# A change to a kernel

A Trainium2 kernel in raw Bass. Each change is traced through the code before it is run; then its result is given, and at the end why.

## The inputs

From the reference program:

~~~python
kernel_name = 'mk_metaformer_d2_conv_nchw1024_r4_d5f992'
~~~

The reference program's inputs, by name, type and shape:

~~~text
x: float32 [4, 256, 24, 24]
L0_conv_global_token: float32 [1, 1, 64]
L0_conv_in_proj_w: float32 [256, 64]
L0_conv_conv_w: float32 [128, 4]
L0_conv_conv_b: float32 [128]
L0_conv_x_proj_w: float32 [36, 128]
L0_conv_dt_proj_w: float32 [128, 4]
L0_conv_dt_proj_b: float32 [128]
L0_conv_A_log: float32 [128, 16]
L0_conv_D: float32 [128]
L0_conv_out_proj_w: float32 [64, 128]
L0_ffn_gate_w: float32 [8, 256]
L0_ffn_w1: float32 [8, 1024, 256]
L0_ffn_w2: float32 [8, 256, 1024]
L1_conv_global_token: float32 [1, 1, 64]
L1_conv_in_proj_w: float32 [256, 64]
L1_conv_conv_w: float32 [128, 4]
L1_conv_conv_b: float32 [128]
L1_conv_x_proj_w: float32 [36, 128]
L1_conv_dt_proj_w: float32 [128, 4]
L1_conv_dt_proj_b: float32 [128]
L1_conv_A_log: float32 [128, 16]
L1_conv_D: float32 [128]
L1_conv_out_proj_w: float32 [64, 128]
L1_ffn_gate_w: float32 [8, 256]
L1_ffn_w13_weight: float32 [8, 1024, 256]
L1_ffn_w2_weight: float32 [8, 256, 512]
~~~

## The kernel

This version passes the check below. Parts that the changes do not touch are left out, as marked.

~~~python
from contextlib import ExitStack, contextmanager
import concourse.bass as bass
from concourse import mybir
F32 = mybir.dt.float32
BF16 = mybir.dt.bfloat16
U32 = mybir.dt.uint32
ALU = mybir.AluOpType
ACT = mybir.ActivationFunctionType
AX = mybir.AxisListType.X
P = 128
BATCH, SIDE = 4, 24
PIX = SIDE * SIDE
TOK = BATCH * PIX
ROWS = 4
PT = ROWS * SIDE
T = 4 * PT
NT = TOK // PT
TPB = PIX // PT
N = 16
TAPS = 4
E = 8
# ... lines 22 to 27 left out
CN = 4
# ... lines 29 to 31 left out
BC = 96
# ... lines 33 to 38 left out
PACKW = _at
@contextmanager
def semaphores(nc):
    made = []
    def new(name):
        made.append(nc.alloc_semaphore(name))
        return made[-1]
    yield new
    nc.clear_and_free_semaphores(made)
    nc.all_engine_barrier()
def wait(eng, sem, count):
    if isinstance(count, int) and count <= 0:
        return
    eng.wait_ge(sem, count)
# ... lines 53 to 57 left out
def layer_norm(nc, m, L, eps, tok=None, loads=()):
    X, ps, ones = m["X"], m["ps"], m["ones_c"]
    seq = tok is not None
    NB = 2 * BATCH if seq else 6
    W = TOK // NB
# ... lines 63 to 68 left out
    def rows(v):
# ... lines 70 to 72 left out
    with ExitStack() as ctx:
        new = ctx.enter_context(semaphores(nc))
        sem = {k: new(f"{L}_{k}") for k in ("mean", "cent", "sq", "var", "ln", "rstd", "norm")}
        sq = ctx.enter_context(nc.sbuf_tensor(f"{L}_sq", [P, 2, 2, W], F32))
        rs = ctx.enter_context(nc.sbuf_tensor(f"{L}_rs", [P, 2, 2, W], F32))
        block = ctx.enter_context(nc.Block())
        @block.sync
        def _(sp):
            for dst, src, s in loads:
                sp.dma_start(dst, src).then_inc(s, 16)
        @block.tensor
        def _(pe):
            for q in range(NB + 1):
                if q < NB:
                    wait(pe, sem["cent"], q - 1)
                    for i in range(2):
                        mm = nc.tensor.matmul(ps[:, q % 2, 0:W], ones[:], X[:, i, q * W:(q + 1) * W],
                                              start=(i == 0), stop=(i == 1))
                    mm.then_inc(sem["mean"], 1)
                if q > 0:
                    b = q - 1
                    pe.wait_ge(sem["sq"], 2 * b + 2)
                    wait(pe, sem["ln"], b - 1)
                    for i in range(2):
                        mm = nc.tensor.matmul(ps[:, 2 + b % 2, 0:W], ones[:], sq[:, b % 2, i, :],
                                              start=(i == 0), stop=(i == 1))
                    mm.then_inc(sem["var"], 1)
        @block.vector
        def _(dve):
            if seq:
                dve.wait_ge(loads[0][2], 16)
                for b in range(BATCH):
                    nc.vector.memset(m["Xn"][:, b * IMG:b * IMG + 1], 0.0)
                    nc.vector.tensor_copy(m["Xn"][:, b * IMG + 1:b * IMG + PAD], tok)
            for q in range(NB + 1):
                if q < NB:
                    dve.wait_ge(sem["mean"], q + 1)
                    nc.vector.tensor_tensor(block_of(q), X[:, :, q * W:(q + 1) * W].rearrange(
                        "p i (h w) -> p i h w", w=IN), both(ps[:, q % 2, 0:W]), ALU.subtract
                        ).then_inc(sem["cent"], 1)
                if q > 0:
                    b = q - 1
                    dve.wait_ge(sem["rstd"], b + 1)
                    nc.vector.tensor_tensor(block_of(b), block_of(b), both(rs[:, b % 2, 0, :]), ALU.mult
                                            ).then_inc(sem["norm"], 1)
        @block.scalar
        def _(act):
            nc.scalar.preload_act_table_set(EXP_LN)
            for q in range(NB + 1):
                if q < NB:
                    act.wait_ge(sem["cent"], q + 1)
                    wait(act, sem["var"], q - 1)
                    for i in range(2):
                        nc.scalar.activation(rows(sq[:, q % 2, i, :]), block_of(q)[:, i], ACT.Square
                                             ).then_inc(sem["sq"], 1)
                if q > 0:
                    b = q - 1
                    act.wait_ge(sem["var"], b + 1)
                    wait(act, sem["norm"], b - 1)
                    nc.scalar.activation(rs[:, b % 2, 1, :], ps[:, 2 + b % 2, 0:W], ACT.Ln, bias=eps
                                         ).then_inc(sem["ln"], 1)
                    act.wait_ge(sem["ln"], b + 1)
                    nc.scalar.activation(rs[:, b % 2, 0, :], rs[:, b % 2, 1, :], ACT.Exp, scale=-0.5
                                         ).then_inc(sem["rstd"], 1)
def softplus_steps(nc, act, pool, sem, s, ps, bias, u, dt, w, k):
    def absolute():
        nc.scalar.activation(s["a"], ps, ACT.Abs, bias=bias).then_inc(sem["abs"], 1)
    def relu():
        nc.scalar.activation(s["r"], ps, ACT.Relu, bias=bias).then_inc(sem["relu"], 1)
# ... lines 142 to 152 left out
    def lost():
        pool.wait_ge(sem["g"], k + 1)
        nc.gpsimd.tensor_tensor(s["a"], s["e"], s["g"], ALU.subtract).then_inc(sem["sum"], 1)
    def add_log():
        pool.wait_ge(sem["l"], k + 1)
        pool.wait_ge(sem["sum"], 3 * k + 1)
        nc.gpsimd.tensor_tensor(s["e"], s["a"], s["l"], ALU.add).then_inc(sem["sum"], 1)
    def add_relu():
        pool.wait_ge(sem["relu"], k + 1)
        pool.wait_ge(sem["sum"], 3 * k + 2)
        nc.gpsimd.tensor_tensor(dt, s["e"], s["r"], ALU.add).then_inc(sem["sum"], 1)
    def times_u():
        pool.wait_ge(sem["sum"], 3 * k + 3)
        nc.gpsimd.tensor_tensor(w, dt, u, ALU.mult).then_inc(sem["w"], 1)
    return (absolute, relu, decayed, plus_one, minus_one, log), (lost, add_log, add_relu, times_u)
def mamba(nc, m, L, wp):
    X, Xn, ps, ident = m["X"], m["Xn"], m["ps"], m["ident"]
    def par(name, rows=P):
# ... lines 171 to 174 left out
    FOLDS = ((0, 1, 0), (1, 1, 1), (2, 0, 0), (3, 0, 1), (4, 0, 2))
    with ExitStack() as ctx:
        new = ctx.enter_context(semaphores(nc))
        def sb(name, shape, dt=F32):
            return ctx.enter_context(nc.sbuf_tensor(f"{L}_{name}", shape, dt))
        sem = {k: new(f"{L}_{k}") for k in
               "u_in z_in u zs xp abs relu e f g l sum w hi r1 mid parts b dbu da scan carry hc y yz out res".split()}
        tsem = {k: new(f"{L}_tok_{k}") for k in ("abs", "relu", "e", "f", "g", "l", "sum", "w")}
# ... lines 183 to 194 left out
        sp = {k: sb("sp_" + k, [P, T]) for k in "arefgl"}
# ... lines 196 to 218 left out
        block = ctx.enter_context(nc.Block())
        @block.tensor
        def _(pe):
            def u_in(t, img, which):
                if 0 in which:
                    wait(pe, sem["relu"], t)
                for k in which:
                    g, j, back = FOLDS[k]
                    mm = nc.tensor.matmul(ua_ps[:, j * (T // 2):(j + 1) * (T // 2)], fold[:, g, :],
                                          column(t, img, back), start=(k in (0, 2)), stop=(k in (1, 4)))
                if 4 in which:
                    mm.then_inc(sem["u_in"], 1)
            def z_in(t, img):
# ... lines 232 to 234 left out
                for j in range(2):
                    mm = nc.tensor.matmul(zb_ps[:, j * (T // 2):(j + 1) * (T // 2)], w_z[:, j, :],
                                          column(t, img, 0), start=True, stop=True)
                mm.then_inc(sem["z_in"], 1)
            def project_bc(t, r):
                pe.wait_ge(sem["u"], t + 1)
                wait(pe, sem["zs"], max(t, 1) if isinstance(t, int) else t)
                nc.tensor.matmul(zb_ps[0:BC, :], par("bc"), u[:, r, :], start=True, stop=True).then_inc(sem["xp"], 1)
# ... lines 243 to 259 left out
            def project_out(t):
                pe.wait_ge(sem["yz"], t + 1)
                for j in range(2):
                    mm = nc.tensor.matmul(zb_ps[:, 0:T // 2], w_out[:, j, :], js(yz[:])[:, j, :],
                                          start=(j == 0), stop=(j == 1))
                mm.then_inc(sem["out"], 1)
# ... lines 266 to 315 left out
        def _(act):
            def steps(t, r):
                return softplus_steps(nc, act, None, sem, {k: v[:] for k, v in sp.items()}, ua_ps, par("dt_b"),
# ... lines 319 to 329 left out
            def b_high(t):
                act.wait_ge(sem["xp"], 2 * t + 1)
                wait(act, sem["r1"], t)
                nc.scalar.copy(hi[0:BC, :], zb_ps[0:BC, :]).then_inc(sem["hi"], 1)
            def b_mid(t):
                act.wait_ge(sem["r1"], t + 1)
                wait(act, sem["parts"], t)
                nc.scalar.copy(mid[0:BC, :], r1[0:BC, :]).then_inc(sem["mid"], 1)
# ... lines 338 to 342 left out
            def decay(t, r, n):
                g = t * N + n
                if n == 0:
                    act.wait_ge(sem["sum"], 3 * t + 3)
# ... lines 347 to 354 left out
            nc.scalar.copy(w_dt[:], bank(0, P)).then_inc(s_tok, 1)
# ... lines 356 to 366 left out
            of_tok = softplus_steps(nc, act, None, tsem, {k: tok[:, 2 + q:3 + q] for q, k in enumerate("arefgl")},
# ... lines 368 to 377 left out
            def tile(t, r, more):
                for n in range(N):
                    decay(t, r, n)
                    if not more:
                        continue
                    if n == A0:
                        b_high(t + 1)
                    if n == A0 + 1:
                        dt_head(t + 1, 1 - r)
                        steps(t + 1, r)[2]()
                    if n == A0 + 2:
                        b_mid(t + 1)
                        steps(t + 1, r)[3]()
                    if n == A0 + 3:
                        steps(t + 1, r)[4]()
                    if n == A1:
                        nc.scalar.preload_act_table_set(LN)
                        steps(t + 1, r)[5]()
                        nc.scalar.preload_act_table_set(SILU)
                        if more == 2:
                            silu_u(t + 2, r)
                        silu_z(t + 1, 1 - r)
                        nc.scalar.preload_act_table_set(EXP_LN)
# ... lines 401 to 406 left out
        def _(dve):
# ... lines 408 to 420 left out
            def times_b(t, r, n):
# ... lines 422 to 426 left out
                nc.vector.tensor_tensor(dbu[:, n % NDBU, :], w[:, r, :], b_ps(n), ALU.mult).then_inc(sem["dbu"], 1)
# ... lines 428 to 436 left out
            def gate(t, r):
# ... lines 438 to 440 left out
                nc.vector.tensor_tensor(yz[:], zs[:, r, :], y_ps[r], ALU.mult).then_inc(sem["yz"], 1)
# ... lines 442 to 448 left out
            nc.vector.tensor_scalar(diagD[:], ident[:], par("D"), None, ALU.mult).then_inc(s_fold, 1)
            dve.wait_ge(s_tok, 4)
            nc.vector.tensor_scalar(ubc[:], m["ones"][:], tok[:, 0:1], None, ALU.mult).then_inc(s_tok, 1)
# ... lines 452 to 456 left out
            nc.vector.tensor_scalar(carry[:, 0, :], bank(5, N), tok[:, 9:10], None, ALU.mult).then_inc(s_tok, 1)
            dve.wait_ge(s_tok, 8)
            def tile(t, r, p, slot, last):
                for n in range(N):
                    if n + 1 < N:
                        times_b(t, r, n + 1)
                    elif not last:
                        times_b(t + 1, 1 - r, 0)
                    scan(t, n, slot)
                    if n == D_GATE and not (isinstance(t, int) and t == 0):
                        gate(t - 1, 1 - r)
                    if n == D_SPLIT and not last:
                        split_one(t + 1, 1 - r, p + 1)
                    if n == D_SPLIT + 2 and not last:
                        split_two(t + 1, 1 - r)
                    if n == D_RES and not (isinstance(t, int) and t == 0):
                        residual(t - 1)
# ... lines 474 to 485 left out
        def _(pool):
            def steps(t, r):
                return softplus_steps(nc, None, pool, sem, {k: v[:] for k, v in sp.items()}, None, None,
# ... lines 489 to 499 left out
            for step in softplus_steps(nc, None, pool, tsem, {k: tok[:, 2 + q:3 + q] for q, k in enumerate("arefgl")},
                                       None, None, tok[:, 0:1], tok[:, 8:9], tok[:, 9:10], 0)[1]:
                step()
            def tile(t, r, p, last):
                for n in range(N):
                    times_c(t, r, p, n)
                    if not last:
                        if n == P0:
                            steps(t + 1, 1 - r)[0]()
                        if n == P1:
                            steps(t + 1, 1 - r)[1]()
                        if n == P1 + 1:
                            wait(pool, sem["da"], t * N)
                            steps(t + 1, 1 - r)[2]()
                        if n == P1 + 2:
                            wait(pool, sem["dbu"], t * N)
                            steps(t + 1, 1 - r)[3]()
# ... lines 517 to 521 left out
        def _(sp_):
            def count(v):
                return v if isinstance(v, int) else sp_.to_reg(v)
            def spread_c(t, r, p):
                spread, stored, split = count(16 * p), count(16 * (p + 1)), count(t + 1)
                used = [count((t - 2) * N + (k + 1) * CN) for k in range(N // CN)]
                sp_.wait_ge(sem["r1"], split)
                for k in range(N // CN):
                    wait(sp_, s_cld[r][k], spread)
                sp_.dma_start(c_rows[r], r1[N:2 * N, :]).then_inc(s_cst[r], 16)
                sp_.wait_ge(s_cst[r], stored)
                for k in range(N // CN):
                    wait(sp_, sem["hc"], used[k])
                    src = c_rows[r, k * CN:(k + 1) * CN, :].rearrange("n t -> (n t)").unsqueeze(0).to_broadcast([P, CN * T])
                    sp_.dma_start(crep[:, r, k * CN:(k + 1) * CN, :].rearrange("p n t -> p (n t)"), src
                                  ).then_inc(s_cld[r][k], 16)
            def pair(p):
                spread_c(2 * p, 0, p)
                spread_c(2 * p + 1, 1, p)
            tile_pairs(sp_, pair)
TS = 128
KT = (2 * TOK + E * (TS - 1)) // TS
NQ = TOK // P
D = 256
KD = (KT + 1) // 2
class Chain:
    def __init__(self, eng, sem):
        self.eng, self.sem, self.n = eng, sem, 0
    def __call__(self, ins):
        self.n += 1
        ins.then_inc(self.sem, 1)
        self.eng.wait_ge(self.sem, self.n)
def route(nc, m, L, gate, grouped):
    ps, iota = m["ps"], m["iota"]
    Xn = m["Xn"][:, 0:2 * TOK].rearrange("p (q i t) -> p q i t", i=2, t=P)
    rows = m["Xn"][:, 0:2 * TOK].rearrange("p (q d) -> p q d", d=D)
    with ExitStack() as ctx:
        new = ctx.enter_context(semaphores(nc))
# ... lines 560 to 567 stand in the diff
        one = sb("one", [P, 4, NQ])
        cnt = sb("cnt", [P, 4, E])
# ... lines 570 to 575 stand in the diff
            return v.unsqueeze(2).to_broadcast([P, NQ, E])
        def per_expert(v):
            return v.unsqueeze(1).to_broadcast([P, NQ, E])
        flat = "p q e -> p (q e)"
        @block.tensor
        def _(pe):
            for q in range(NQ):
                for i in range(2):
                    mm = nc.tensor.matmul(ps[:, 0, q * E:(q + 1) * E], Xn[:, q, i, :],
                                          gate[:, i * E:(i + 1) * E], start=(i == 0), stop=(i == 1))
            mm.then_inc(sem["logit"], 1)
            for q in range(NQ):
                b = 1 + q % 4
                wait(pe, sem["rows_d"] if q % 2 else sem["rows_a"], (q - 4) // 2 + 1 if q >= 4 else 0)
                for i in range(2):
                    mm = nc.tensor.transpose(ps[:, b, i * P:(i + 1) * P], Xn[:, q, i, :], m["ident"][:])
                mm.then_inc(sem["turned"], 1)
            pe.wait_ge(sem["marks"], 1)
# ... lines 594 to 599 stand in the diff
                act.wait_ge(sem["turned"], q + 1)
                nc.scalar.copy(rows[:, q, :], ps[:, 1 + q % 4, 0:D]).then_inc(sem["rows_a"], 1)
            act.wait_ge(sem["ask_e"], 1)
            if grouped:
                nc.scalar.activation(sc[:], sc[:], ACT.Exp).then_inc(sem["expo"], 1)
            else:
                nc.scalar.activation(one[:, 1, :], one[:, 0, :], ACT.Exp).then_inc(sem["expo"], 1)
        @block.vector
        def _(dve):
            link = Chain(dve, sem["chain"])
            for q in range(1, NQ, 2):
                dve.wait_ge(sem["turned"], q + 1)
                nc.vector.tensor_copy(rows[:, q, :], ps[:, 1 + q % 4, 0:D]).then_inc(sem["rows_d"], 1)
            dve.wait_ge(sem["logit"], 1)
            link(nc.vector.tensor_copy(lg[:].rearrange(flat), ps[:, 0, 0:NQ * E]))
            def top(values):
                for q in range(NQ):
                    ins = nc.vector.max(mx[:, q, :], values[:, q, :])
# ... lines 618 to 622 left out
            if not grouped:
                top(lg)
                nc.vector.tensor_tensor(one[:, 0, :], mx[:, :, 1], mx[:, :, 0], ALU.subtract).then_inc(sem["ask_e"], 1)
                dve.wait_ge(sem["expo"], 1)
# ... lines 627 to 629 left out
            else:
                link(nc.vector.tensor_reduce(one[:, 0, :], lg[:], AX, ALU.max))
                nc.vector.tensor_tensor(sc[:], lg[:], per_token(one[:, 0, :]), ALU.subtract).then_inc(sem["ask_e"], 1)
                dve.wait_ge(sem["expo"], 1)
# ... lines 634 to 662 left out
            nc.vector.tensor_tensor(mp[:], tmp[:], ma[:], ALU.subtract).then_inc(sem["marks"], 1)
            dve.wait_ge(sem["rank"], 1)
            K = TOK // TS
            link(nc.vector.tensor_copy(cnt[:, 0, :], ps[:, 6, 0:E]))
            link(nc.vector.tensor_scalar(steps[:, 0:K], iota[:, 0:K], float(TS), None, ALU.mult))
            link(nc.vector.tensor_tensor(big[:, 0:E * K].rearrange("p (e k) -> p e k", e=E),
                                         cnt[:, 0, :].unsqueeze(2).to_broadcast([P, E, K]),
                                         steps[:, 0:K].unsqueeze(1).to_broadcast([P, E, K]), ALU.is_gt))
            link(nc.vector.tensor_reduce(cnt[:, 1, :], big[:, 0:E * K].rearrange("p (e k) -> p e k", e=E), AX, ALU.add))
            link(nc.vector.tensor_tensor_scan(cnt[:, 2, :], m["ones"][:, 0:E], cnt[:, 1, :], 0.0, ALU.mult, ALU.add))
            link(nc.vector.tensor_tensor(cnt[:, 3, :], cnt[:, 2, :], cnt[:, 1, :], ALU.subtract))
            link(nc.vector.tensor_scalar(cnt[:, 3, :], cnt[:, 3, :], float(TS), None, ALU.mult))
            link(nc.vector.tensor_tensor(big[:].rearrange("p (k e) -> p k e", e=E),
                                         cnt[:, 2, :].unsqueeze(1).to_broadcast([P, 2 * KD, E]),
                                         iota[:, 0:2 * KD].unsqueeze(2).to_broadcast([P, 2 * KD, E]), ALU.is_le))
            link(nc.vector.tensor_reduce(tef[:], big[:].rearrange("p (k e) -> p k e", e=E), AX, ALU.add))
            link(nc.vector.tensor_scalar(tef[:], tef[:], float(E - 1), None, ALU.min))
            link(nc.vector.tensor_copy(m["tile_e"][:], tef[:]))
            link(nc.vector.tensor_tensor(sc[:], ps[:, 5, 0:NQ * E].rearrange("p (q e) -> p q e", e=E),
                                         per_expert(cnt[:, 3, :]), ALU.add))
# ... lines 683 to 702 stand in the diff
    HB = FB // 2 if gated else FB
    BF = 4
    NBH = FB // BF
    NBK = 2 * NBH
    AB = 1 if gated else NBH
    with ExitStack() as ctx:
        new = ctx.enter_context(semaphores(nc))
        def sb(name, shape, dt=F32):
            return ctx.enter_context(nc.sbuf_tensor(f"{L}_{name}", shape, dt))
        def sems(name, n=2):
# ... lines 713 to 727 stand in the diff
        def loop(eng, body):
            body(0, 0)
            body(1, 1)
            with eng.Fori(1, (KD - 1) // 2) as p:
                body(2 * p, 0)
                body(2 * p + 1, 1)
            for k in range(2 * ((KD - 1) // 2), KD):
# ... lines 735 to 753 stand in the diff
            for k in range(2 * ((KD - 3) // 2), KD):
                if k + 2 < KD:
# ... lines 756 to 768 stand in the diff
                mm.then_inc(sem["turned"], 1)
            def body(k, r):
                e = [pe.value_load(m["tile_e"][0:1, bass.ds(2 * k + h, 1)], min_val=0, max_val=E - 1)
                     for h in range(tiles(k))]
                pe.wait_ge(sem["xt"], k + 1)
                for h in range(tiles(k)):
                    pe.wait_ge(sem["staged"], 2 * k + h + 1)
                    for b in range(NBH):
                        if gated:
                            wait(pe, sem["up" if b else "act"], (k - 1) * 2 + h + 1)
                        else:
                            wait(pe, sem["act"], (k - 1) * NBK + h * NBH + b + 1)
                        for f in range(BF * b, BF * (b + 1)):
                            for i in range(2):
                                mm = nc.tensor.matmul(
                                    ps[:, h * NBH + b, (f % BF) * TS:(f % BF + 1) * TS],
                                    w1_t[:, h, i, f * P:(f + 1) * P],
                                    xT[:, r, i, h, :], start=(i == 0), stop=(i == 1))
                        mm.then_inc(sem["hid"], 1)
                if not (isinstance(k, int) and k == KD - 1):
                    turn(k + 1, 1 - r)
                wait(pe, sem["yev"], k)
                for h in range(tiles(k)):
                    if gated:
                        pe.wait_ge(sem["up"], 2 * k + h + 1)
                    else:
                        pe.wait_ge(sem["act"], k * NBK + (h + 1) * NBH)
                    for f in range(HB):
                        mm = nc.tensor.matmul(ps[:, 7, h * D:(h + 1) * D], hT[:, r, h, f, :],
                                              w2[:, bass.ds(e[h], 1), f, :].rearrange("p e d -> p (e d)"),
                                              start=(f == 0), stop=(f == HB - 1))
                mm.then_inc(sem["out"], 1)
# ... lines 801 to 805 left out
        def _(act):
            def body(k, r):
                wait(act, sem["out"], k - 1)
                for h in range(tiles(k)):
                    for b in range(AB):
                        act.wait_ge(sem["hid"], k * NBK + h * NBH + b + 1)
                        dst = (gl if gated else hT)[:, r, h, BF * b:BF * (b + 1), :].rearrange("p b t -> p (b t)")
                        nc.scalar.activation(dst, ps[:, h * NBH + b, :], ACT.Silu if gated else ACT.Gelu
                                             ).then_inc(sem["act"], 1)
            loop(act, body)
        @block.vector
        def _(dve):
            def move_x(k, r):
                dve.wait_ge(sem["turned"], k + 1)
                wait(dve, sem["hid"], (k - 1) * NBK)
                nc.vector.tensor_copy(xT[:, r].rearrange("p i h t -> p (i h t)"), ps[:, 6, :]
                                      ).then_inc(sem["xt"], 1)
            def stage(k, h):
                e = dve.value_load(m["tile_e"][0:1, bass.ds(2 * k + h, 1)], min_val=0, max_val=E - 1)
                wait(dve, sem["hid"], (k - 1) * NBK + (h + 1) * NBH)
                nc.vector.tensor_copy(w1_t[:, h].rearrange("p i f -> p (i f)"),
                                      w1[:, bass.ds(e, 1)].rearrange("p e i f -> p (e i f)")).then_inc(sem["staged"], 1)
            def body(k, r):
                n = tiles(k)
                more = tiles(k + 1) if not (isinstance(k, int) and k == KD - 1) else 0
                for h in range(2):
                    if gated and h < n:
                        dve.wait_ge(sem["hid"], k * NBK + h * NBH + 2)
                        dve.wait_ge(sem["act"], 2 * k + h + 1)
                        if h == 0:
                            wait(dve, sem["out"], k - 1)
                        nc.vector.tensor_tensor(hT[:, r, h].rearrange("p b t -> p (b t)"),
                                                gl[:, r, h].rearrange("p b t -> p (b t)"),
                                                ps[:, h * NBH + 1, :], ALU.mult).then_inc(sem["up"], 1)
                    if h < more:
                        stage(k + 1, h)
                if more:
# ... lines 843 to 849 stand in the diff
            for s in loaded[0::2]:
                dve.wait_ge(s, 16)
            for h in range(2):
                stage(0, h)
            loop(dve, body)
def combine(nc, m, L):
    X, ps = m["X"], m["ps"]
    NB = 4
    with ExitStack() as ctx:
        new = ctx.enter_context(semaphores(nc))
        got = ctx.enter_context(nc.sbuf_tensor(f"{L}_got", [P, NB, 2, D], F32))
        mix = ctx.enter_context(nc.sbuf_tensor(f"{L}_mix", [P, NB, 2, D], F32))
# ... lines 862 to 880 stand in the diff
        @block.vector
        def _(dve):
            for q in range(NQ + 1):
                if q < NQ:
                    dve.wait_ge(sem["scaled"], q + 1)
                    wait(dve, sem["turned"], q - NB + 1)
                    nc.vector.scalar_tensor_tensor(out=mix[:, q % NB, 1, :], in0=got[:, q % NB, 1, :],
                                                   scalar=m["p01"][:, 1, q:q + 1], in1=mix[:, q % NB, 0, :],
                                                   op0=ALU.mult, op1=ALU.add).then_inc(sem["mixed"], 1)
                if q > 0:
                    b = q - 1
                    dve.wait_ge(sem["turned"], b + 1)
                    x = X[:, :, b * P:(b + 1) * P]
                    nc.vector.tensor_tensor(x, x, ps[:, b % 4, 0:D].rearrange("p (i t) -> p i t", i=2), ALU.add
                                            ).then_inc(sem["added"], 1)
        @block.tensor
        def _(pe):
            for q in range(NQ):
                pe.wait_ge(sem["mixed"], q + 1)
                wait(pe, sem["added"], q - 3)
                for i in range(2):
                    mm = nc.tensor.transpose(ps[:, q % 4, i * P:(i + 1) * P], mix[:, q % NB, 1, i * P:(i + 1) * P],
                                             m["ident"][:])
                mm.then_inc(sem["turned"], 1)
def program(nc, inputs, out):
    with ExitStack() as ctx:
        def sb(name, shape, dt=F32):
            return ctx.enter_context(nc.sbuf_tensor(name, shape, dt))
        m = {
            "ps": ctx.enter_context(nc.psum_tensor("ps", [P, 8, 512], F32)),
            "X": sb("X", [P, 2, TOK]),
            "Xn": sb("Xn", [P, BATCH * IMG]),
            "ident": sb("ident", [P, P]),
            "ones": sb("ones", [P, P]),
            "ones_c": sb("ones_c", [P, P]),
# ... lines 916 to 966 stand in the diff
                    nc.sbuf_tensor(f"L{layer}_w2", [P, E, HB, D], F32) as w2:
                loaded = [new(f"L{layer}_w{k}") for k in range(2 * E)]
                loads = [(w1[:, e].rearrange("p i f -> p (i f)"), inputs[f"up{layer}"][e], loaded[2 * e]) for e in range(E)] \
                    + [(w2[:, e].rearrange("p b d -> p (b d)"), inputs[f"down{layer}"][e], loaded[2 * e + 1]) for e in range(E)]
                layer_norm(nc, m, f"L{layer}t", 1e-5, loads=loads)
                route(nc, m, f"L{layer}r", gates[:, layer, :], gated)
                experts(nc, m, f"L{layer}e", w1, w2, loaded, F, gated)
            combine(nc, m, f"L{layer}s")
        with nc.Block() as block:
            @block.sync
            def _(eng):
                eng.dma_start(out, m["X"][:]).then_inc(s_out, 16)
                eng.wait_ge(s_out, 16)
def pack(np, g):
    a = np.zeros((P, PACKW), np.float32)
    def put(name, v, r0=0, c0=0):
        a[r0:r0 + v.shape[0], PACK[name][0] + c0:PACK[name][0] + c0 + v.shape[1]] = v
# ... lines 984 to 997 left out
    put("dt_b", g("dt_proj_b").reshape(P, 1))
    put("D", g("D").reshape(P, 1))
    put("A", g("A_log"))
    return a
def host_arrays(np, inputs):
    x = np.asarray(inputs["x"]).reshape(BATCH, 64, 2, 2, PIX)
    arrays = {"x": np.ascontiguousarray(x.transpose(3, 1, 2, 0, 4)).reshape(P, 2, TOK)}
    for l in range(2):
        arrays[f"pack{l}"] = pack(np, lambda k: np.asarray(inputs[f"L{l}_conv_{k}"]))
    arrays["ident"] = np.eye(P, dtype=np.float32)
    sel = np.zeros((BC, N, P), np.float32)
    for r in range(BC):
        if r % 32 < N:
            sel[r, r % 32, :] = 1
    arrays["sel"] = sel
    mask = np.zeros((P, 2), np.float32)
    mask[32:, 0] = -1
# ... lines 1015 to 1021 stand in the diff
        return np.ascontiguousarray(w.transpose(tuple(range(n - 4)) + (n - 1, n - 3, n - 2, n - 4)))
    for l, (up, down) in enumerate((("w1", "w2"), ("w13_weight", "w2_weight"))):
        arrays[f"gate{l}"] = chans_first(np.asarray(inputs[f"L{l}_ffn_gate_w"])).reshape(P, 2 * E)
        arrays[f"up{l}"] = chans_first(np.asarray(inputs[f"L{l}_ffn_{up}"])).reshape(E, P, -1)
        w2 = np.asarray(inputs[f"L{l}_ffn_{down}"])
        w2 = w2.reshape(E, 64, 2, 2, -1, P).transpose(0, 5, 4, 2, 3, 1)
        arrays[f"down{l}"] = np.ascontiguousarray(w2).reshape(E, P, -1)
    return arrays
def kernel(**inputs):
    import numpy as np
    import concourse.bacc as bacc
    from concourse.bass_utils import run_bass_kernel_spmd
    nc = bacc.Bacc("TRN2", target_bir_lowering=False, num_devices=1)
    arrays = host_arrays(np, inputs)
    aps = {k: nc.dram_tensor(f"in_{k}", a.shape, mybir.dt.from_np(a.dtype), kind="ExternalInput").ap()
           for k, a in arrays.items()}
    out = nc.dram_tensor("out", (P, 2, TOK), F32, kind="ExternalOutput").ap()
# ... lines 1039 to 1042 left out
~~~

## The check

Each version is built for the chip and then run in the instruction-level simulator with its race detector on. The run must end, and the outputs must be finite and agree with the reference within bounds. A version can fail by a data race, a semaphore race, a deadlock, NaN or inf, wrong values, a read of memory that it has not written, or a refusal by the build. The simulator fills memory that was never written with NaN and refuses most reads of bytes that still belong to an earlier tile.

## Change 1, to the kernel above

~~~diff
--- before.py
+++ after.py
@@ -560,8 +560,8 @@
         def sb(name, shape, dt=F32):
             return ctx.enter_context(nc.sbuf_tensor(f"{L}_{name}", shape, dt))
         sem = {k: new(f"{L}_{k}") for k in
-               "logit turned rows_a rows_d expo ask_e marks rank chain slots".split()}
-        s_sent = [new(f"{L}_sent{k}") for k in range(2)]
+               "logit turned rows_a rows_d expo ask_e marks rank chain match map".split()}
+        s_sent = new(f"{L}_sent")
         lg, mx, ixf, ma, mb, sc, mp, tmp = (sb(k, [P, NQ, E]) for k in ("lg", "mx", "ixf", "ma", "mb", "sc", "mp", "tmp"))
         ix = sb("ix", [P, NQ, E], U32)
         g8 = sb("g8", [P, NQ, E])
@@ -570,6 +570,13 @@
         steps = sb("steps", [P, TOK // TS])
         big = sb("big", [P, 2 * KD * E])
         tef = sb("tef", [P, 2 * KD])
+        slot = sb("slot", [P, 2, NQ], U32)
+        part = sb("part", [P, 2, 2, NQ], U32)
+        partf = sb("partf", [P, 2, 2 * NQ])
+        at_p = sb("at_p", [P, 2 * NQ, P], BF16)
+        at_k = sb("at_k", [P, 2 * NQ, KT], BF16)
+        who = sb("who", [P, 2 * NQ, 2, KT], BF16)
+        back = sb("back", [P, 4, KT])
         ones_row = m["ones"][:, 0:NQ]
         block = ctx.enter_context(nc.Block())
         def per_token(v):
@@ -594,6 +601,11 @@
             nc.tensor.matmul(ps[:, 5, 0:NQ * E], m["tri"][:], ma[:].rearrange(flat), start=True, stop=False)
             nc.tensor.matmul(ps[:, 5, 0:NQ * E], m["ones"][:], mp[:].rearrange(flat), start=False, stop=True)
             nc.tensor.matmul(ps[:, 6, 0:E], m["ones"][:], cnt[:, 3, :], start=True, stop=True).then_inc(sem["rank"], 1)
+            pe.wait_ge(sem["match"], 1)
+            for c in range(2 * NQ):
+                mm = nc.tensor.matmul(ps[:, 7, 0:2 * KT], at_p[:, c, :], who[:, c].rearrange("p a k -> p (a k)"),
+                                      start=(c == 0), stop=(c == 2 * NQ - 1))
+            mm.then_inc(sem["map"], 1)
         @block.scalar
         def _(act):
             for q in range(0, NQ, 2):
@@ -683,20 +695,38 @@
             for s, mark in ((0, lg), (1, mb)):
                 link(nc.vector.tensor_tensor(tmp[:], mark[:], sc[:], ALU.mult))
                 link(nc.vector.tensor_reduce(one[:, 2 + s, :], tmp[:], AX, ALU.add))
-                link(nc.vector.tensor_copy(m["slots"][:, s, :], one[:, 2 + s, :]))
-            nc.vector.engine_nop().then_inc(sem["slots"], 1)
-        @block.gpsimd
-        def _(pool):
-            pool.wait_ge(sem["slots"], 1)
-            pool.wait_ge(sem["rows_a"], NQ // 2)
-            pool.wait_ge(sem["rows_d"], NQ // 2)
-            for q in range(NQ):
-                for s in range(2):
-                    nc.gpsimd.indirect_dma_start(
-                        out=m["xs"], out_offset=bass.IndirectOffsetOnAxis(ap=m["slots"][:, s, q:q + 1], axis=0),
-                        in_=rows[:, q, :], in_offset=None).then_inc(s_sent[s], 16)
-            for s in range(2):
-                pool.wait_ge(s_sent[s], 16 * NQ)
+                link(nc.vector.tensor_copy(slot[:, s, :], one[:, 2 + s, :]))
+            link(nc.vector.tensor_scalar(part[:, 0], slot[:], 7, None, ALU.logical_shift_right))
+            link(nc.vector.tensor_scalar(part[:, 1], slot[:], P - 1, None, ALU.bitwise_and))
+            link(nc.vector.tensor_copy(partf[:].rearrange("p a c -> p (a c)"), part[:].rearrange("p a s q -> p (a s q)")))
+            C2 = 2 * NQ
+            nc.vector.tensor_tensor(at_p[:], iota[:].unsqueeze(1).to_broadcast([P, C2, P]),
+                                    partf[:, 1, :].unsqueeze(2).to_broadcast([P, C2, P]), ALU.is_equal)
+            link(nc.vector.tensor_tensor(at_k[:], iota[:, 0:KT].unsqueeze(1).to_broadcast([P, C2, KT]),
+                                         partf[:, 0, :].unsqueeze(2).to_broadcast([P, C2, KT]), ALU.is_equal))
+            nc.vector.tensor_tensor(who[:, :, 0, :], at_k[:], iota[:, 1:C2 + 1].unsqueeze(2).to_broadcast([P, C2, KT]), ALU.mult)
+            nc.vector.tensor_scalar(who[:, :, 1, :], at_k[:], m["row"][:], None, ALU.mult).then_inc(sem["match"], 1)
+            dve.wait_ge(sem["map"], 1)
+            link(nc.vector.tensor_copy(back[:, 3, :], ps[:, 7, KT:2 * KT]))
+            link(nc.vector.scalar_tensor_tensor(out=back[:, 0, :], in0=ps[:, 7, 0:KT], scalar=float(P), in1=back[:, 3, :],
+                                                op0=ALU.mult, op1=ALU.add))
+            link(nc.vector.tensor_scalar(back[:, 1, :], back[:, 0, :], 0.5, None, ALU.is_lt))
+            link(nc.vector.tensor_tensor(back[:, 1, :], back[:, 1, :], m["spare"][:], ALU.mult))
+            link(nc.vector.tensor_scalar(back[:, 0, :], back[:, 0, :], float(-P), None, ALU.add))
+            link(nc.vector.tensor_tensor(m["give"][:], back[:, 1, :], back[:, 0, :], ALU.add))
+            link(nc.vector.tensor_scalar(back[:, 2, :], back[:, 0, :], float(TOK), None, ALU.is_ge))
+            link(nc.vector.tensor_scalar(back[:, 2, :], back[:, 2, :], float(-TOK), None, ALU.mult))
+            link(nc.vector.tensor_tensor(back[:, 2, :], back[:, 2, :], back[:, 0, :], ALU.add))
+            link(nc.vector.tensor_scalar(m["take"][:], back[:, 2, :], 0.0, None, ALU.max))
+        @block.sync
+        def _(sp):
+            G = 6
+            for q in range(0, NQ, G):
+                sp.wait_ge(sem["rows_a"], (q + G) // 2)
+                sp.wait_ge(sem["rows_d"], (q + G) // 2)
+                sp.dma_start(m["tok_rows"][q * P:(q + G) * P, :].rearrange("(q p) d -> p q d", p=P), rows[:, q:q + G, :]
+                             ).then_inc(s_sent, 16)
+            sp.wait_ge(s_sent, 16 * (NQ // G))
 def experts(nc, m, L, w1, w2, loaded, F, gated):
     ps, ident = m["ps"], m["ident"]
     FB = F // P
@@ -713,15 +743,15 @@
             return [new(f"{L}_{name}{k}") for k in range(n)]
         s_x, s_y = sems("x"), sems("y")
         sem = {k: new(f"{L}_{k}") for k in
-               "turned xt staged hid act up out yev".split()}
+               "turned xt staged hid act up out yev take give".split()}
         xr = sb("xr", [P, 2, 2, D])
         xT = sb("xT", [P, 2, 2, 2, TS])
         hT = sb("hT", [P, 2, 2, HB, TS])
         gl = sb("gl", [P, 2, 2, HB, TS]) if gated else None
         yt = sb("yt", [P, 2, 2, D])
         w1_t = m["Xn"][:, 0:4 * F].rearrange("p (h i f) -> p h i f", h=2, i=2)
-        xs_v = m["xs"].rearrange("(k h p) d -> k p h d", h=2, p=P)
-        ys_v = m["ys"].rearrange("(k h p) d -> k p h d", h=2, p=P)
+        rows_of = {k: sb(k, [P, 2, 2], U32) for k in ("take", "give")}
+        done = sb("done", [P, 1])
         block = ctx.enter_context(nc.Block())
         def tiles(k):
             return KT % 2 if isinstance(k, int) and k == KD - 1 and KT % 2 else 2
@@ -735,19 +765,27 @@
                 body(k, k % 2)
         def times(k, r):
             return k // 2 + 1 if isinstance(k, int) else (k - r) // 2 + 1
-        @block.sync
-        def _(sp):
+        @block.gpsimd
+        def _(pool):
+            def index(name, k, r):
+                copy, n = rows_of[name], tiles(k)
+                src = m[name][:, bass.ds(2 * k, n)]
+                nc.gpsimd.tensor_tensor(copy[:, r, 0:n], src, m["ones"][:, 0:n], ALU.mult).then_inc(sem[name], 1)
+                pool.wait_ge(sem[name], k + 1)
+                nc.gpsimd.tensor_tensor(done[:], m["ones"][:, 0:1], m["ones"][:, 1:2], ALU.mult)
+                return [bass.IndirectOffsetOnAxis(ap=copy[:, r, h:h + 1], axis=0) for h in range(n)]
             def load(k, r):
-                wait(sp, sem["turned"], k - 1)
-                sp.dma_start(xr[:, r, :, :], xs_v[bass.ds(k, 1)].rearrange("k p h d -> p (k h) d")
-                             if not isinstance(k, int) else xs_v[k]).then_inc(s_x[r], 16)
+                wait(pool, sem["turned"], k - 1)
+                for h, rows in enumerate(index("take", k, r)):
+                    nc.gpsimd.indirect_dma_start(out=xr[:, r, h, :], out_offset=None, in_=m["tok_rows"], in_offset=rows).then_inc(s_x[r], 16)
             def store(k, r):
-                sp.wait_ge(sem["yev"], k + 1)
-                sp.dma_start(ys_v[bass.ds(k, 1)].rearrange("k p h d -> p (k h) d")
-                             if not isinstance(k, int) else ys_v[k], yt[:, r, :, :]).then_inc(s_y[r], 16)
+                pool.wait_ge(sem["yev"], k + 1)
+                for h, rows in enumerate(index("give", k, r)):
+                    nc.gpsimd.indirect_dma_start(out=m["ys"], out_offset=rows, in_=yt[:, r, h, :],
+                                                 in_offset=None).then_inc(s_y[r], 16)
             load(0, 0)
             load(1, 1)
-            with sp.Fori(0, (KD - 3) // 2) as p:
+            with pool.Fori(0, (KD - 3) // 2) as p:
                 for r in range(2):
                     load(2 * p + r + 2, r)
                     store(2 * p + r, r)
@@ -756,13 +794,13 @@
                     load(k + 2, k % 2)
                 store(k, k % 2)
             for r in range(2):
-                sp.wait_ge(s_y[r], 16 * ((KD - r + 1) // 2))
+                pool.wait_ge(s_y[r], 16 * sum(tiles(k) for k in range(r, KD, 2)))
         @block.tensor
         def _(pe):
             def turn(k, r):
-                pe.wait_ge(s_x[r], 16 * times(k, r))
+                pe.wait_ge(s_x[r], 32 * (times(k, r) - 1) + 16 * tiles(k))
                 wait(pe, sem["xt"], k)
-                for h in range(2):
+                for h in range(tiles(k)):
                     for i in range(2):
                         mm = nc.tensor.transpose(ps[:, 6, (2 * i + h) * P:(2 * i + h + 1) * P],
                                                  xr[:, r, h, i * P:(i + 1) * P], ident[:])
@@ -843,7 +881,7 @@
                     move_x(k + 1, 1 - r)
                 dve.wait_ge(sem["out"], k + 1)
                 if not (isinstance(k, int) and k < 2):
-                    dve.wait_ge(s_y[r], 16 * (times(k, r) - 1))
+                    dve.wait_ge(s_y[r], 32 * (times(k, r) - 1))
                 nc.vector.tensor_copy(yt[:, r, 0:n, :].rearrange("p h d -> p (h d)"), ps[:, 7, 0:n * D]
                                       ).then_inc(sem["yev"], 1)
             move_x(0, 0)
@@ -862,19 +900,16 @@
         s_got = [new(f"{L}_got{k}") for k in range(NB)]
         sem = {k: new(f"{L}_{k}") for k in "scaled mixed turned added".split()}
         block = ctx.enter_context(nc.Block())
-        @block.gpsimd
-        def _(pool):
+        @block.sync
+        def _(sp):
+            ys = m["ys"][0:2 * TOK, :].rearrange("(s q p) d -> q p s d", s=2, p=P)
             for q in range(NQ):
-                wait(pool, sem["mixed"], q - NB + 1)
-                for s in range(2):
-                    nc.gpsimd.indirect_dma_start(
-                        out=got[:, q % NB, s, :], out_offset=None, in_=m["ys"],
-                        in_offset=bass.IndirectOffsetOnAxis(ap=m["slots"][:, s, q:q + 1], axis=0)
-                        ).then_inc(s_got[q % NB], 16)
+                wait(sp, sem["mixed"], q - NB + 1)
+                sp.dma_start(got[:, q % NB, :, :], ys[q]).then_inc(s_got[q % NB], 16)
         @block.scalar
         def _(act):
             for q in range(NQ):
-                act.wait_ge(s_got[q % NB], 32 * (q // NB + 1))
+                act.wait_ge(s_got[q % NB], 16 * (q // NB + 1))
                 wait(act, sem["mixed"], q - NB + 1)
                 nc.scalar.activation(mix[:, q % NB, 0, :], got[:, q % NB, 0, :], ACT.Copy,
                                      scale=m["p01"][:, 0, q:q + 1]).then_inc(sem["scaled"], 1)
@@ -916,51 +951,44 @@
             "sel": sb("sel", [BC, N, P], BF16),
             "mask": sb("mask", [P, 2]),
             "tri": sb("tri", [P, P]),
-            "iota": sb("iota", [P, 64]),
-            "slots": sb("slots", [P, 2, NQ], U32),
+            "iota": sb("iota", [P, P]),
+            "row": sb("row", [P, 1]),
+            "spare": sb("spare", [P, KT]),
+            "take": sb("take", [P, KT]),
+            "give": sb("give", [P, KT]),
             "p01": sb("p01", [P, 2, NQ]),
             "tile_e": sb("tile_e", [P, 2 * KD], mybir.dt.int32),
-            "xs": nc.dram_tensor("slot_rows", (KD * 2 * TS, D), F32, kind="Internal").ap(),
+            "tok_rows": nc.dram_tensor("tok_rows", (TOK, D), F32, kind="Internal").ap(),
             "c_rows": nc.dram_tensor("c_rows", (2, N, T), F32, kind="Internal").ap(),
-            "ys": nc.dram_tensor("slot_results", (KD * 2 * TS, D), F32, kind="Internal").ap(),
+            "ys": nc.dram_tensor("results", (2 * TOK + KT * TS, D), F32, kind="Internal").ap(),
         }
-        wp = sb("wp", [P, PACKW])
         gates = sb("gates", [P, 2, 2 * E])
-        s_load = [ctx.enter_context(nc.semaphore(f"load{k}")) for k in range(8)]
-        s_zero = ctx.enter_context(nc.semaphore("zeroed"))
+        s_load = [ctx.enter_context(nc.semaphore(f"load{k}")) for k in range(10)]
         s_one = ctx.enter_context(nc.semaphore("one"))
         s_out = ctx.enter_context(nc.semaphore("stored"))
-        with nc.sbuf_tensor("sel_f", [BC, N, P], F32) as sel_f, nc.sbuf_tensor("zero", [P, 2048], F32) as zero, nc.Block() as block:
+        with nc.sbuf_tensor("sel_f", [BC, N, P], F32) as sel_f, nc.Block() as block:
             @block.sync
             def _(eng):
                 loads = [(m["X"][:], inputs["x"]), (m["ident"][:], inputs["ident"]), (sel_f[:], inputs["sel"]),
                          (m["mask"][:], inputs["mask"]),
                          (m["tri"][:], inputs["tri"]), (m["iota"][:], inputs["iota"]), (gates[:, 0, :], inputs["gate0"]),
-                         (gates[:, 1, :], inputs["gate1"])]
+                         (gates[:, 1, :], inputs["gate1"]), (m["row"][:], inputs["row"]), (m["spare"][:], inputs["spare"])]
                 for s, (dst, src) in zip(s_load, loads):
                     eng.dma_start(dst, src).then_inc(s, 16)
-                eng.wait_ge(s_one, 3)
-                rows = 2048 // D * P
-                for a in range(0, KD * 2 * TS, rows):
-                    b = min(a + rows, KD * 2 * TS)
-                    eng.dma_start(m["xs"][a:b, :].rearrange("(p r) d -> p (r d)", p=P), zero[:, 0:(b - a) // P * D]
-                                  ).then_inc(s_zero, 16)
                 for s in s_load:
                     eng.wait_ge(s, 16)
-                eng.wait_ge(s_zero, 16 * -(-KD * 2 * TS // rows))
             @block.vector
             def _(eng):
-                nc.vector.memset(zero[:], 0.0).then_inc(s_one, 1)
                 nc.vector.memset(m["ones"][:], 1.0).then_inc(s_one, 1)
                 nc.vector.memset(m["ones_c"][:], 1.0 / 256).then_inc(s_one, 1)
                 eng.wait_ge(s_load[2], 16)
                 nc.vector.tensor_copy(m["sel"][:], sel_f[:]).then_inc(s_one, 1)
         a, b = PACK["tok"]
         for layer, gated in enumerate((False, True)):
-            with semaphores(nc) as new:
+            with nc.sbuf_tensor(f"L{layer}_wp", [P, PACKW], F32) as wp, semaphores(nc) as new:
                 layer_norm(nc, m, f"L{layer}c", 1e-6, wp[:, a:b],
                            [(wp[:], inputs[f"pack{layer}"], new(f"L{layer}_pack"))])
-            mamba(nc, m, f"L{layer}", wp)
+                mamba(nc, m, f"L{layer}", wp)
             F = 1024
             HB = F // P // (2 if gated else 1)
             with semaphores(nc) as new, nc.sbuf_tensor(f"L{layer}_w1", [P, E, 2, F], F32) as w1, \
@@ -1015,7 +1043,9 @@
     mask[64:, 1] = -1
     arrays["mask"] = mask
     arrays["tri"] = np.triu(np.ones((P, P), np.float32), 1)
-    arrays["iota"] = np.tile(np.arange(64, dtype=np.float32), (P, 1))
+    arrays["iota"] = np.tile(np.arange(P, dtype=np.float32), (P, 1))
+    arrays["row"] = np.arange(P, dtype=np.float32).reshape(P, 1)
+    arrays["spare"] = arrays["row"] + np.arange(KT, dtype=np.float32) * np.float32(TS) + np.float32(2 * TOK + P)
     def chans_first(w):
         w = w.reshape(w.shape[:-1] + (64, 2, 2))
         n = w.ndim
~~~

### Trace

1. Hunks in order.
   - Route semaphores: `slots` goes, `match` and `map` come, and `s_sent` becomes a single semaphore.
   - Route buffers: `slot`, `part`, `partf`, `at_p`, `at_k`, `who`, `back`.
   - Route PE: 36 matmuls into bank 7, columns 0:86.
   - Route DVE: builds the inverse map into `m["give"]` and `m["take"]`. The pool scatter goes, and a sync store of `rows` into `tok_rows` comes.
   - Experts: sync loads and stores become pool gathers and scatters, with `take`/`give` semaphores, index copies and `done`. The `s_x`/`s_y` counts change, and `turn` transposes only `tiles(k)` halves.
   - Combine: pool gathers become sync loads, 16 per q.
   - Program: `iota` widens to 128; `row`, `spare`, `take`, `give` come; `wp` becomes per layer; `zero` and `s_zero` go.
   - Host: new `iota`, `row`, `spare`.

2. Constants. TOK = 2304, NQ = 18, KT = (4608 + 1016)//128 = 43, KD = 22, C2 = 36. `tiles(21)` is 1 and every other pair has 2.

3. Map arithmetic. `part[:, 0]` is slot >> 7, the tile (0..42), and `part[:, 1]` is slot & 127. The flattening `p (a s q)` gives c = 18s + q. `at_p` marks the row inside a tile and `at_k` the tile, so PSUM row p, column k sums at most one (token, c): c + 1 in the first 43 columns and the token row in the next 43. Can bf16 lose a value? `iota[:, 1:C2 + 1]` reaches 36 and `row` 127, both exact, and accumulation is fp32. So `back[:, 0]` becomes 128(c+1) + row, and after `float(-P)` it is 2304s + 128q + row. An empty slot gives -128. The numbers hold.

4. Give and take ranges. For an empty slot, `spare` is row + 128k + 4608 + 128; adding -128 leaves 4608 + 128k + row, at most 4608 + 5503 = 10111. `ys` has 4608 + 5504 = 10112 rows, so this is in bounds. Destinations are unique, both within one scatter and between scatters. `take` subtracts 2304 when at least 2304, and the max turns -128 into 0, a valid `tok_rows` row. Repeats are only in a gather source.

5. DVE ordering in route. Could `who` read a stale `at_k`? The `at_k` write is wrapped in `link`, whose `wait_ge` follows. `at_p` has no increment of its own. PE waits on `match`, attached to a later DVE instruction; the Trainium skill makes ScalarE/VectorE queues strict FIFO and engine-attached updates fire on completion. The earlier `at_p` and first `who` half precede it in that queue, and the next write does not start until the pipe has drained. Every `back` operation is linked, including the in-place ones.

6. Bank 7 and the PE. The route uses banks 0, 1 to 4, 5 and 6 elsewhere. `start=(c == 0)` clears bank 7 and the group stays alone there. DVE reads it only after `map` = 1, attached to the last matmul. `scalar_tensor_tensor` has one PSUM input, `in0`, so the one-PSUM-input rule is met. Does PE's wait for `match` block `rank`? `rank` is issued before it, and DVE needs only `rank` to reach `match`; no cycle.

7. Token store. For q = 0 the waits are `rows_a` >= 3 and `rows_d` >= 3, which cover rows 0,2,4 and 1,3,5. For q = 12 they are 9 and 9, all rows. `sp.wait_ge(s_sent, 48)` is the total of three DMAs, so `tok_rows` has landed before the block ends. The removed pool waits on `rows_a` and `rows_d` are replaced by these.

8. Pool index copies. `index("take", k, r)` writes `copy[:, r, 0:n]`, increments once and waits for k + 1, so the first trip waits 1 and the last, k = 21, waits 22. The sources are fp32 SBUF tensors of integers up to 10111, exact in fp32, and GpSimd touches no PSUM. Could an index be overwritten while a gather still reads it? `load(k)` waits `turned` >= k - 1, which means `turn(k - 2)` completed, and that waited for `s_x[r]`. For `give`, `store(k)` waits `yev` >= k + 1, and DVE waited `s_y` >= 32(times - 1) before that. Both reuses close. `done` is only written, and each rewrite comes behind `pool.wait_ge(sem[name], k + 1)`, whose increment is on an instruction issued after the earlier write.

9. Counts in experts. `s_x`: k = 0 waits 32, k = 2 waits 64, k = 21 waits 32·10 + 16 = 336, exactly the sum of 21 DMAs. Two DMAs do share a semaphore, the hazard the Trainium skill names, but the wait is for the full total of everything issued, because `load(k + 2)` follows `turned`. `s_y`: k = 2 waits 32, k = 21 waits 320 for k = 1..19. Final: r = 0 waits 16·22, r = 1 waits 16·21. All match.

10. Pool loop. It runs p = 0..8: loads 2..19, stores 0..17; the tail does loads 20, 21 and stores 18..21. `load(2)` needs `turned` >= 1, from `load(0)`; `store(0)` needs `yev` = 1, which needs loads 0 and 1 at most. There is no cycle.

11. Last odd tile. `turn(21)` writes only h = 0 columns of bank 6, while `move_x` copies all 512. The other columns still hold `turn(20)` data, written and finite, and the k = 21 matmuls use h = 0 only. The unloaded `xr[:, 1, 1]` is not read by `turn(21)`. This is no unwritten read.

12. Combine. `ys[q]` views (s q p) as p, s, d, matching 2304s + 128q + row. Scatter destinations below 4608 are all covered by real assignments. ACT waits 16(q//4 + 1) per slot, one DMA each. Reuse waits `mixed` >= q - 3, after DVE read both halves.

13. Program setup. Ten loads, ten semaphores, index 2 still `sel_f`. The removed `wait_ge(s_one, 3)` guarded `zero`; the `sel` copy was already beyond that count and rested on the block's end. `row` and `spare` are loaded and waited for. `wp` is live through `mamba`, which is now inside the `with`; its bytes are reused only after that block.

14. Space. Route adds 9216 + 3096 + 6192 + 688 + 720 = 19912 bytes beside about 7.8 KB, about 27.7 KB. Layer 0 experts needs 4096·3 + 16384 = 28672 at the same depth and formerly had `wp` resident as well. So route is not a new peak. Mamba grows by about 650 bytes; its total cannot be formed because lines are left out.

15. Weighing. No printed line yields a fault. The riskiest new access is the indirect DMA reading a freshly written index copy on GpSimd, closed by `pool.wait_ge(sem[name], k + 1)`. What remains is unseen lines and the Mamba space total. A pass is forecast.

Verdict before the run: it passes the check (chance of passing: 82 in 100).

### Result

The version was refused by the build.

~~~text
AssertionError: tensor_tensor on nc.gpsimd: an integer mult needs in0, in1 and out of one dtype, got dt.float32, dt.float32 and dt.uint32 (neuron-cc: NCC_EBIR028 "Integer TensorTensor operation mult requires matching dtypes for all operands"); convert first, or use nc.vector.tensor_tensor
  line 768, in experts: @block.gpsimd
  line 786, in _: load(0, 0)
  line 779, in load: for h, rows in enumerate(index("take", k, r)):
  line 773, in index: nc.gpsimd.tensor_tensor(copy[:, r, 0:n], src, m["ones"][:, 0:n], ALU.mult).then_inc(sem[name], 1)
~~~

## Trying a fix

The message refuses a GpSimd `tensor_tensor` mult whose operands are `dt.float32`, `dt.float32` and `dt.uint32`. In `index`, `src` is a slice of `m["take"]`, allocated F32, and `m["ones"]` is F32; the output `copy` comes from `rows_of`, allocated U32. The call stack reaches it at `load(0, 0)`, and `store` would meet it with `give`. The change set it off by using a multiplication by one as the conversion. The repair has to fill the U32 row indices that the indirect DMAs read here, with no mixed-dtype arithmetic. A GpSimd `tensor_copy` converts in one instruction and keeps the increment and its wait. Moving the conversion to VectorE would need new cross-engine semaphores. The other printed GpSimd mults, `done` and `times_u`, show no integer output; the latter's operand allocations are likely F32.

~~~diff
--- before.py
+++ after.py
@@ -771,5 +771,5 @@
                 copy, n = rows_of[name], tiles(k)
                 src = m[name][:, bass.ds(2 * k, n)]
-                nc.gpsimd.tensor_tensor(copy[:, r, 0:n], src, m["ones"][:, 0:n], ALU.mult).then_inc(sem[name], 1)
+                nc.gpsimd.tensor_copy(copy[:, r, 0:n], src).then_inc(sem[name], 1)
                 pool.wait_ge(sem[name], k + 1)
                 nc.gpsimd.tensor_tensor(done[:], m["ones"][:, 0:1], m["ones"][:, 1:2], ALU.mult)
~~~

The copy has no arithmetic operand pair, so the dtype rule for integer mult no longer applies, and both index names use the same line. Values are whole numbers from 0 to 10111, so conversion is exact. Counts, buffers and waits stay the same. The risk is a limit on the converting copy or a fault in the experts block, combine or space that the refusal hid. Steps 4, 9 and 10 support the ranges and counts, so a pass is more likely. Chance of passing: 77 in 100.

The patched version passed the check.

The run confirms that the copying index line builds and passes; the patched version was not run on a chip. The patch cures the fault for the check and gives up nothing. The claim that moving the conversion to VectorE "would need new cross-engine semaphores" is false. Route's DVE block could fill U32 `take` and `give` tiles, ordered by the block's end as now. The requirement "with no mixed-dtype arithmetic" is also too strict: the message refuses the mixed integer mult on `nc.gpsimd` and itself offers `nc.vector.tensor_tensor`.

## Why change 1 failed

The deciding rule comes from the message: in a `tensor_tensor` on `nc.gpsimd`, an integer `mult` needs one dtype for both inputs and the output, so multiplying fp32 values by ones that way cannot serve as a cast to U32. Before the change no such multiply made row indices. VectorE's `tensor_copy` converted them in route into the U32 tile `m["slots"]`, and the indirect DMAs read that tile directly.

On a chip. The build refuses this version, so no program exists and nothing reaches a chip.

The trace in hindsight. Step 8 went wrong. It quoted "`copy[:, r, 0:n]`" and checked the value range, PSUM access and reuse, but never set the three operand dtypes side by side. It noted fp32 sources and assumed that a multiply by one may write integers on GpSimd. The printed declarations show the mix before a run. The Trainium skill's GPSIMD page gives a same-dtype condition for the exact integer add; the rule for `mult` rests on the message.

Step 12 was wrong to say that DVE read both halves of `got`. ACT reads `got[:, q % NB, 0, :]` and DVE reads only half 1. The reuse is still closed, because DVE waits for `scaled` before the instruction that increments `mixed`.

In step 5 the clause that the next write does not start until the pipe has drained is too broad, since a Vector instruction that is not held starts earlier. The in-order queue and the increment on the last write are what that step can rest on.

Step 15's "No printed line yields a fault" fell with step 8. The ranges of step 4 and the counts of steps 9 and 10 hold, and the patched version passed with them unchanged.

To carry over. When a change adds a GpSimd `tensor_tensor` multiply that writes an integer tile, compare the declared dtypes of both inputs and the output. A multiply by ones is not a dtype conversion there, while `tensor_copy` served as one in the patched version.
